# A change to a kernel

A Trainium2 kernel in raw Bass. Each change is traced through the code before it is run; then its result is given, and at the end why.

## The inputs

From the reference program:

~~~python
kernel_name = 'mk_xattn_ffn_d4_seqx_r4_8c924f'
~~~

The reference program's inputs, by name, type and shape:

~~~text
x: float32 [2, 1024, 256]
ctx_1024: float32 [2, 77, 256]
mask_BxS2_bf0: bool [2, 77]
mask_Bx1xSxS2_fk0: float32 [2, 1, 1024, 77]
L0_xattn_Wq: float32 [256, 256]
L0_xattn_bq: float32 [256]
L0_xattn_Wk: float32 [256, 256]
L0_xattn_bk: float32 [256]
L0_xattn_Wv: float32 [256, 256]
L0_xattn_bv: float32 [256]
L0_xattn_Wo: float32 [256, 256]
L0_xattn_bo: float32 [256]
L0_ffn_kernel: bfloat16 [256, 256]
L0_ffn_input_scale: float32 [1]
L0_ffn_kernel_scale: float32 [1]
L0_ffn_bias: bfloat16 [256]
L1_xattn_Wq: float32 [1024, 256]
L1_xattn_Wk: float32 [1024, 256]
L1_xattn_Wv: float32 [1024, 256]
L1_xattn_Wu: float32 [256, 1024]
L1_xattn_bu: float32 [256]
L1_xattn_qn_w: float32 [64]
L1_xattn_qn_b: float32 [64]
L1_xattn_kn_w: float32 [64]
L1_xattn_kn_b: float32 [64]
L1_ffn_router_w: float32 [8, 256]
L1_ffn_w1: float32 [8, 1024, 256]
L1_ffn_w2: float32 [8, 256, 1024]
L2_xattn_w1: float32 [256, 1024]
L2_xattn_b1: float32 [1024]
L2_xattn_w2: float32 [1024, 256]
L2_xattn_b2: float32 [256]
L2_xattn_g1: float32 [256]
L2_xattn_beta1: float32 [256]
L2_xattn_g2: float32 [256]
L2_xattn_beta2: float32 [256]
L2_xattn_g3: float32 [256]
L2_xattn_beta3: float32 [256]
L2_ffn_wg: float32 [256, 8]
L2_ffn_w1: float32 [8, 256, 512]
L2_ffn_w3: float32 [8, 256, 512]
L2_ffn_w2: float32 [8, 512, 256]
L3_xattn_Wq: float32 [256, 256]
L3_xattn_bq: float32 [256]
L3_xattn_Wk: float32 [256, 256]
L3_xattn_bk: float32 [256]
L3_xattn_Wv: float32 [256, 256]
L3_xattn_bv: float32 [256]
L3_xattn_Wo: float32 [256, 256]
L3_xattn_bo: float32 [256]
L3_ffn_clip_x: float32 [1]
L3_ffn_clip_down: float32 [1]
L3_ffn_w_gate: float32 [704, 256]
L3_ffn_w_up: float32 [704, 256]
L3_ffn_w_down: float32 [256, 704]
~~~

## The kernel

This version passes the check below. Parts that the changes do not touch are left out, as marked.

~~~python
from contextlib import ExitStack
import concourse.bass as bass
from concourse import mybir
F32 = mybir.dt.float32
F32R = mybir.dt.float32r
BF16 = mybir.dt.bfloat16
I32 = mybir.dt.int32
U8 = mybir.dt.uint8
ALU = mybir.AluOpType
ACT = mybir.ActivationFunctionType
AX = mybir.AxisListType
RMAX = bass.bass_isa.ReduceOp.max
P = 128
D = 256
KC = D // P
T = 2048
NT = T // P
# ... lines 18 to 20 left out
NG = NT // G
# ... lines 22 to 28 left out
EPS = 1e-5
E = 8
# ... lines 31 to 39 left out
    def __init__(self, nc, ctx, i):
        def sb(name, shape, dt=F32):
            return ctx.enter_context(nc.sbuf_tensor("ww_" + name, shape, dt))
        self.nc, self.i = nc, i
        sem = Semaphores(nc, ctx, "ww_")
        self.wq, self.wk, self.wv = (sb(n, [P, KC, WC * P]) for n in ("wq", "wk", "wv"))
        self.wq_hi, self.wq_lo = sb("wq_hi", [P, KC, WC * P], F32R), sb("wq_lo", [P, KC, WC * P], F32R)
        self.wo, self.cols, self.bo = sb("wo", [P, WC, D]), sb("cols", [P, 4]), sb("bo", [1, D])
        self.mean = sb("mean", [P, 2, KC, H])
        self.qk_loaded, self.rest_loaded, self.chain_sem = sem("qk_loaded"), sem("rest_loaded"), sem("chain")
        self.rest = 0
# ... lines 51 to 57 left out
        self.rest = 48
# ... lines 59 to 72 left out
        part = weights[step % 4 // 2][:, step % 2, :] if step < 4 else weights[(step - 1) % 4 // 2][:, (step - 1) % 2, :]
# ... lines 74 to 90 left out
    scale, width = WIDE ** -0.5, 2 * KEYS
    with ExitStack() as ctx:
        def sb(name, shape, dt=F32):
            return ctx.enter_context(nc.sbuf_tensor("L1_" + name, shape, dt))
        sem = Semaphores(nc, ctx, "L1_")
# ... lines 96 to 101 left out
        qnb, first = sb("qnb", [P, P]), sb("first", [1, P])
        krstd, ktmp, kvar = sb("krstd", [H, CK]), sb("ktmp", [H, CK]), sb("kvar", [H, CK])
        st, mv, pad = sb("st", [P, NT, 6]), sb("mv", [P, NT, 2]), sb("pad", [P, 1])
        var, rstd, tmp = sb("var", [P, NT]), sb("rstd", [P, NT]), sb("tmp", [P, NT])
# ... lines 106 to 110 left out
        mx, den = sb("mx", [P, 3, H]), sb("den", [P, 3, H])
# ... lines 112 to 114 left out
        ps = ctx.enter_context(nc.psum_tensor("L1_ps", [P, 8, BANK], F32))
# ... lines 116 to 118 left out
        cleared, value_psum, value_ready = sem("cleared"), sem("value_psum"), sem("value_ready")
# ... lines 120 to 124 left out
        exp_ready, recip_ready, probs_ready = sem("exp_ready"), sem("recip_ready"), sem("probs_ready")
# ... lines 126 to 143 left out
        place = {job: r for r, job in enumerate(ring)}
# ... lines 145 to 570 left out
    def __init__(self, tag, wq, wk, wv, wo, bo, bq, bk, bv, mask, mask_is_bool, beside=None):
        self.tag, self.wq, self.wk, self.wv, self.wo, self.bo = tag, wq, wk, wv, wo, bo
        self.bq, self.bk, self.bv = bq, bk, bv
        self.mask, self.mask_is_bool, self.beside = mask, mask_is_bool, beside
        self.scale = 16 ** -0.5
class Chain:
    def __init__(self, eng, sem, base=0, pad=None):
        self.eng, self.sem, self.base, self.pad, self.n = eng, sem, base, pad, 0
    def __call__(self, ins):
        ins.then_inc(self.sem, 1)
        self.n += 1
    def wait(self):
        if not isinstance(self.base, int) or self.base + self.n:
            self.eng.wait_ge(self.sem, self.base + self.n)
    def wait_apart(self):
        self.wait()
        self(self.eng.memset(self.pad, 0.0))
def spread(ap, axis, shape):
    return ap.unsqueeze(axis).broadcast_to(shape)
class Semaphores:
    def __init__(self, nc, ctx, tag):
        self.nc, self.tag, self.held = nc, tag, []
        ctx.callback(self.clear)
# ... lines 594 to 605 left out
def inverse_sqrt(nc, chain, v, r, t):
    chain(nc.vector.tensor_scalar(t.bitcast(I32), v.bitcast(I32), 1, None, ALU.logical_shift_right))
    chain.wait()
    chain(nc.vector.tensor_scalar(r.bitcast(I32), t.bitcast(I32), -1.0, float(0x5F3759DF), ALU.mult, ALU.add))
    for _ in range(3):
        chain.wait()
        chain(nc.vector.tensor_tensor(t, r, r, ALU.mult))
        chain.wait()
        chain(nc.vector.scalar_tensor_tensor(out=t, in0=t, scalar=-0.5, in1=v, op0=ALU.mult, op1=ALU.mult))
        chain.wait()
        chain(nc.vector.scalar_tensor_tensor(out=r, in0=t, scalar=1.5, in1=r, op0=ALU.add, op1=ALU.mult))
class Norm:
    STEPS = G + 3 + RSQRT_STEPS
    def __init__(self, nc, ctx, tag):
        def sb(name, shape):
            return ctx.enter_context(nc.sbuf_tensor(tag + name, shape, F32))
        self.nc = nc
        self.st, self.mv, self.pad = sb("st", [P, G, 6]), sb("mv", [P, G, 2]), sb("pad", [P, 1])
        self.var, self.rstd, self.tmp = sb("var", [P, G]), sb("rstd", [P, G]), sb("tmp", [P, G])
# ... lines 625 to 642 left out
    lo = c * width // P * P
# ... lines 644 to 657 left out
def fp8_product(nc, k, i):
    with ExitStack() as ctx:
        def sb(name, shape, dt=F32):
            return ctx.enter_context(nc.sbuf_tensor("f8_" + name, shape, dt))
        sem = Semaphores(nc, ctx, "f8_")
# ... lines 663 to 670 left out
        ident = sb("ident", [P, P], BF16)
        st, mv, pad = sb("st", [P, NT, 6]), sb("mv", [P, NT, 2]), sb("pad", [P, 1])
        var, rstd, tmp = sb("var", [P, NT]), sb("rstd", [P, NT]), sb("tmp", [P, NT])
# ... lines 674 to 811 left out
def route(nc, k, tag, hT, router, probs):
    with ExitStack() as ctx:
        def sb(name, shape, dt=F32):
            return ctx.enter_context(nc.sbuf_tensor(tag + name, shape, dt))
        sem = Semaphores(nc, ctx, tag)
# ... lines 817 to 820 left out
        den = sb("rden", [P, NT])
        ps_t = ctx.enter_context(nc.psum_tensor(tag + "ps_rt", [P, KC, GT], F32))
        ps_l = ctx.enter_context(nc.psum_tensor(tag + "ps_rl", [P, NT * E], F32))
# ... lines 824 to 826 left out
        hT_ready, hg_ready, hi_ready = sem("r_hT_ready"), sem("r_hg_ready"), sem("r_hi_ready")
        logits_group, logits_psum = sem("r_logits_group"), sem("r_logits_psum")
        max_ready, shifted, exp_ready, chain_sem = sem("r_max"), sem("r_shifted"), sem("r_exp"), sem("r_chain")
# ... lines 830 to 888 left out
ROWS = T + 2 * P
TILE = 2 * P
TILES = 2 * T // TILE + E - 1
SLOTS = 2 * TILES
LOADS = 2
def top2_experts(nc, k, i):
    with ExitStack() as ctx:
        def sb(name, shape, dt=F32):
            return ctx.enter_context(nc.sbuf_tensor("t2_" + name, shape, dt))
        sem = Semaphores(nc, ctx, "t2_")
        rows = nc.dram_tensor("t2_rows", (ROWS, D), F32, kind="Internal").ap()
        total = nc.dram_tensor("t2_total", (ROWS, D), F32, kind="Internal").ap()
        ps = ctx.enter_context(nc.psum_tensor("t2_ps", [P, 8, BANK], F32))
        experts = sb("experts", [P, TILES], I32)
        index = sb("index", [P, SLOTS], I32)
# ... lines 904 to 1097 left out
def dispatch_to_tiles(nc, k, i, ctx, sem, ps, rows, total, experts, index, slot_gate, experts_ready, index_ready,
                      rows_stored):
    def sb(name, shape, dt=F32):
        return ctx.enter_context(nc.sbuf_tensor("t2d_" + name, shape, dt))
    PAIRS = 2 * NT
# ... lines 1103 to 1105 left out
    probs = sb("probs", [P, NT, E])
    mx, den = sb("mx", [P, NT]), sb("den", [P, NT])
    st, mv = sb("st", [P, NT, 6]), sb("mv", [P, NT, 2])
    var, rstd, tmp, pad = sb("var", [P, NT]), sb("rstd", [P, NT]), sb("tmp", [P, NT]), sb("pad", [P, 1])
    empty = sb("empty", [P, 2, D])
    before8, before, ones = sb("before8", [P, E, E]), sb("before", [P, P]), sb("ones", [P, P], BF16)
    before_b = sb("before_b", [P, P], BF16)
    more, same = sb("more", [P, NT, E * E]), sb("same", [P, NT, E * E])
    rank, sel, picked = sb("rank", [P, NT * E]), sb("sel", [P, NT, E]), sb("picked", [P, (NT + 1) * E], BF16)
    lanes, places, tiles_i = sb("lanes", [P, P]), sb("places", [P, SLOTS]), sb("tiles_i", [P, TILES])
    token, spare = sb("token", [P, NT]), sb("spare", [P, SLOTS])
    count = sb("count", [P, E], I32)
    tiles, first, last = sb("tiles", [P, E]), sb("first", [P, E]), sb("last", [P, E])
    tri, past, expert = sb("tri", [P, E, E]), sb("past", [P, TILES, E]), sb("expert", [P, TILES])
    slot = sb("slot", [P, NT, E])
    pair, both = sb("pair", [P, 2, NT]), sb("both", [P, NT])
    own, gate = sb("own", [P, 2, NT, E]), sb("gate", [P, 2, NT])
    at, hi_i, lo_i = sb("at", [P, PAIRS], I32), sb("hi_i", [P, PAIRS], I32), sb("lo_i", [P, PAIRS], I32)
    hi, lo = sb("hi", [P, PAIRS]), sb("lo", [P, PAIRS])
# ... lines 1125 to 1127 left out
    loaded, h_ready, hT_psum, hT_ready = sem("d_loaded"), sem("d_h_ready"), sem("d_hT_psum"), sem("d_hT_ready")
    logits_psum, shifted, exp_ready = sem("d_logits"), sem("d_shifted"), sem("d_exp")
    iota_ready, cleared = sem("d_iota"), sem("d_cleared")
    picked_ready, order_psum = sem("d_picked"), sem("d_order")
    lane_ready, slots_psum = sem("d_lane"), sem("d_slots")
    chain_sem = sem("d_chain")
    PARTS = 4
    with nc.Block() as block:
        ps_l = ps[:, 4, 0:NT * E]
        ps_o = ps[:, 5, 0:(NT + 1) * E]
# ... lines 1138 to 1151 left out
        def _(pool):
# ... lines 1153 to 1161 left out
            nc.gpsimd.iota(spare[:], [[0, TILES], [P, 2]], base=T + 1, channel_multiplier=1,
                           allow_small_or_imprecise_dtypes=True).then_inc(iota_ready, 1)
        @block.scalar
        def _(act):
# ... lines 1166 to 1169 left out
            nc.scalar.activation(probs[:], probs[:], ACT.Exp).then_inc(exp_ready, 1)
        @block.tensor
        def _(pe):
            def turn(g):
                if g >= 2:
                    pe.wait_ge(hT_ready, g - 1)
# ... lines 1176 to 1184 left out
            for g in range(NG):
                if g + 1 < NG:
                    turn(g + 1)
                pe.wait_ge(hT_ready, g + 1)
# ... lines 1189 to 1207 left out
        def _(dve):
            chain = Chain(dve, chain_sem, 0, pad[:])
# ... lines 1210 to 1229 left out
            wide = [P, NT, E]
            chain(nc.vector.tensor_reduce(mx[:], logits, AX.X, ALU.max))
            chain.wait()
            nc.vector.tensor_tensor(probs[:], logits, spread(mx[:], 2, wide), ALU.subtract).then_inc(shifted, 1)
# ... lines 1234 to 1240 left out
            shape = [P, NT, E, E]
# ... lines 1242 to 1258 left out
            dve.wait_ge(iota_ready, 5)
# ... lines 1260 to 1278 left out
            nc.vector.tensor_scalar(experts[:], expert[:], float(E - 1), None, ALU.min).then_inc(experts_ready, 1)
# ... lines 1280 to 1290 left out
            four = [P, 2, NT, E]
# ... lines 1292 to 1312 left out
            part = PAIRS // PARTS
            for q in range(PARTS):
                ms = slice(q * part, (q + 1) * part)
                nc.vector.tensor_tensor(lane[:, ms, :], spread(lanes[:], 1, [P, part, P]), spread(lo[:, ms], 2, [P, part, P]),
                                        ALU.is_equal).then_inc(lane_ready, 1)
# ... lines 1318 to 1331 left out
BT = NT // B
# ... lines 1333 to 1339 left out
def transformer_block(nc, k, i):
    scale = float(D) ** -0.5
    with ExitStack() as ctx:
        def sb(name, shape, dt=F32):
            return ctx.enter_context(nc.sbuf_tensor("tb_" + name, shape, dt))
        sem = Semaphores(nc, ctx, "tb_")
# ... lines 1346 to 1350 left out
        after = sb("after", [P, P])
# ... lines 1352 to 1362 left out
        mx, nmx, den = sb("mx", [P, 2 * G]), sb("nmx", [P, 2 * G]), sb("den", [P, 2 * G])
        rden = sb("rden", [P, 2 * G])
        ps = ctx.enter_context(nc.psum_tensor("tb_ps", [P, 8, BANK], F32))
# ... lines 1366 to 1381 left out
        def place(q):
# ... lines 1383 to 1393 left out
        def _(pe):
# ... lines 1395 to 1398 left out
            done = {s_taken: 0, c_taken: 0, f_taken: 0}
# ... lines 1400 to 1411 left out
            def attend_self(q):
# ... lines 1413 to 1415 left out
                def scores(u):
# ... lines 1417 to 1420 left out
                    for lo in range(0, keys, BANK):
                        hi = min(keys, lo + BANK)
# ... lines 1423 to 1450 left out
            def turn(q, y, ready, psum_sem):
                pe.wait_ge(y0T_ready, len(normed))
                pe.wait_ge(ready, q + 1)
# ... lines 1454 to 1458 left out
            def attend_context(q):
# ... lines 1460 to 1468 left out
                for u in range(G):
# ... lines 1470 to 1472 left out
                    nc.tensor.transpose(ps[0:KEYS, 4 + u % 2, u // 2 * P:u // 2 * P + P],
                                        pc[:, u, :], k.ident[:]).then_inc(cT_psum, 1)
# ... lines 1475 to 1508 left out
        def _(act):
# ... lines 1510 to 1513 left out
            def attend_self(q):
                b, t0 = place(q)
                n0 = q * G
                def exp(u):
# ... lines 1518 to 1520 left out
                    nc.scalar.activation(p[:, u, 0:keys], src, ACT.Exp, bias=nmx[:, u:u + 1], scale=scale,
                                         accum_out=den[:, u:u + 1]).then_inc(s_exp, 1)
# ... lines 1523 to 1531 left out
            def attend_context(q):
# ... lines 1533 to 1535 left out
                for u in range(G):
                    act.wait_ge(c_max, n0 + u + 1)
                    nc.scalar.activation(pc[:, u, :], ps[:, u, 0:KEYS], ACT.Exp, bias=nmx[:, G + u:G + u + 1],
                                         scale=scale, accum_out=den[:, G + u:G + u + 1]).then_inc(c_exp, 1)
# ... lines 1540 to 1553 left out
        def _(pool):
            chain = Chain(pool, pool_chain)
            def scale_shift(q, y, normed, which, ready):
                own = y[:, q % B]
# ... lines 1558 to 1560 left out
                nc.gpsimd.tensor_tensor(own, own, spread(affine[:, which + 1, :], 1, [P, G, D]), ALU.add
                                        ).then_inc(ready, 1)
                pool.wait_ge(ready, q + 1)
# ... lines 1564 to 1571 left out
            def feed(q):
                b, t0 = place(q)
                scale_shift(q, y3, y3n_ready, 4, y3_ready)
                own = k.x[:, b * BT + t0:b * BT + t0 + G, :]
                nc.gpsimd.tensor_tensor(own, own, y3[:, b], ALU.add).then_inc(x_added, 1)
# ... lines 1577 to 1579 left out
        def _(dve):
# ... lines 1581 to 1585 left out
            def sums_free():
                for ready, groups in normed.items():
                    dve.wait_ge(ready, groups * G)
# ... lines 1589 to 1591 left out
            def attend_self(q):
                b, t0 = place(q)
                n0 = q * G
                def maximum(u):
# ... lines 1596 to 1598 left out
                    own = row[:, t * P:(t + 1) * P]
# ... lines 1600 to 1620 left out
            def attend_context(q):
# ... lines 1622 to 1630 left out
                for u in range(G):
                    c = G + u
                    dve.wait_ge(c_out, n0 + u + 1)
                    chain(nc.vector.reciprocal(rden[:, c:c + 1], den[:, c:c + 1]))
# ... lines 1635 to 1654 left out
CAPACITY = 1024
CHID = 512
CHC = CHID // P
BIT_PAIRS = 15
VALUES = 3
# ... lines 1660 to 1666 stand in the diff
    h = sb("h", [P, NT, D])
    hT = sb("hT", [P, 2, KC, GT])
    rw = sb("rw", [P, KC, E])
    probs = sb("probs", [P, NT, E])
    mx, den = sb("mx", [P, NT]), sb("den", [P, NT])
    st, mv = sb("st", [P, NT, 6]), sb("mv", [P, NT, 2])
# ... lines 1673 to 1713 stand in the diff
                act.wait_ge(hT_psum, g + 1)
                nc.scalar.copy(hT[:, g % 2], ps[:, 2 * (g % 2):2 * (g % 2) + 2, :]).then_inc(hT_ready, 1)
            act.wait_ge(shifted, 1)
            nc.scalar.activation(probs[:], probs[:], ACT.Exp).then_inc(exp_ready, 1)
        @block.tensor
        def _(pe):
            def turn(g):
                if g >= 2:
                    pe.wait_ge(hT_ready, g - 1)
                for u in range(G):
                    t = g * G + u
                    pe.wait_ge(h_ready, t + 1)
                    for kc in range(KC):
                        ins = nc.tensor.transpose(ps[:, 2 * (g % 2) + kc, u * P:(u + 1) * P],
                                                  h[:, t, kc * P:(kc + 1) * P], k.ident[:])
# ... lines 1729 to 1731 left out
            for g in range(NG):
                if g + 1 < NG:
                    turn(g + 1)
                pe.wait_ge(hT_ready, g + 1)
                for u in range(G):
                    t = g * G + u
                    for kc in range(KC):
# ... lines 1739 to 1747 stand in the diff
                    ins = nc.tensor.matmul(out[:, d * E:TE], ones_b[:], marks[:, 0:TE - d * E],
                                           start=False, stop=(d == NT - 1))
                ins.then_inc(done, 1)
            pe.wait_ge(marks_ready, 1)
            nc.tensor.matmul(ps_c[:, 0:E], ones[:], count[:], start=True, stop=True)
            earlier(ps_r, same_b, ranks_psum)
            pe.wait_ge(picked_ready, 1)
            earlier(ps_o, picked, order_psum)
# ... lines 1756 to 1772 stand in the diff
            dve.wait_ge(loaded, 32)
# ... lines 1774 to 1784 stand in the diff
            chain(nc.vector.tensor_reduce(mx[:], logits, AX.X, ALU.max))
            chain.wait()
            nc.vector.tensor_tensor(probs[:], logits, spread(mx[:], 2, wide), ALU.subtract).then_inc(shifted, 1)
            dve.wait_ge(exp_ready, 1)
            chain(nc.vector.tensor_reduce(den[:], probs[:], AX.X, ALU.add))
# ... lines 1790 to 1824 stand in the diff
            chain.wait()
# ... lines 1826 to 1833 stand in the diff
            chain.wait()
            chain(nc.vector.tensor_tensor(s2[:], rest[:], s1[:], ALU.subtract))
            dve.wait_ge(ranks_psum, 1)
            chain(nc.vector.tensor_scalar(need[:], ps_c[:, 0:E], -1.0, float(CAPACITY), ALU.mult, ALU.add))
            chain.wait()
            chain(nc.vector.tensor_tensor(rank[:], ps_r.rearrange("p (t e) -> p t e", e=E), spread(need[:], 1, wide),
                                          ALU.is_lt))
            chain.wait()
            chain(nc.vector.tensor_tensor(same[:], same[:], rank[:].rearrange("p t e -> p (t e)"), ALU.mult))
            chain.wait()
            chain(nc.vector.tensor_tensor(more[:], more[:], same[:], ALU.add))
            chain.wait()
# ... lines 1846 to 1874 stand in the diff
def choice_experts(nc, k, i):
    with ExitStack() as ctx:
        def sb(name, shape, dt=F32):
            return ctx.enter_context(nc.sbuf_tensor("ch_" + name, shape, dt))
        sem = Semaphores(nc, ctx, "ch_")
        rows = nc.dram_tensor("ch_rows", (T, D), F32, kind="Internal").ap()
        total = nc.dram_tensor("ch_total", (T, D), F32, kind="Internal").ap()
        ps = ctx.enter_context(nc.psum_tensor("ch_ps", [P, 8, BANK], F32))
        lo = sb("lo", [P, E, NT])
        place = sb("place", [P, NT, E, MARKS, CSLOTS], BF16)
        index, score = sb("index", [P, E, CSLOTS], I32), sb("score", [P, E, CSLOTS])
        lanes = sb("lanes", [P, P])
# ... lines 1887 to 1894 stand in the diff
        marks, number = sb("marks", [P, MARKS, CSLOTS]), sb("number", [P, CSLOTS])
        hg = sb("hg", [P, 3, G, D])
        hT_hi, hT_lo = sb("hT_hi", [P, 2, KC, GT], F32R), sb("hT_lo", [P, 2, KC, GT], F32R)
        silu, hid = sb("silu", [P, 2, GT]), sb("hid", [P, 2, GT])
# ... lines 1899 to 1907 left out
        w_hi_ready = [sem(f"w_hi_ready{m}") for m in range(3)]
        w_lo_ready = [sem(f"w_lo_ready{m}") for m in range(3)]
        lanes_ready, lane_ready, slots_psum, index_ready = sem("lanes"), sem("lane_ready"), sem("slots"), sem("index_ready")
# ... lines 1911 to 1914 left out
        gu_psum, silu_ready, hid_ready = sem("gu_psum"), sem("silu_ready"), sem("hid_ready")
        hid_hi_ready, hid_lo_ready = sem("hid_hi_ready"), sem("hid_lo_ready")
        y_psum, y_ready = sem("y_psum"), sem("y_ready")
        chain_sem = sem("chain")
# ... lines 1919 to 1930 stand in the diff
            sp.wait_ge(restored, 16)
        @block.gpsimd
        def _(pool):
            def at(s, u):
                return bass.IndirectOffsetOnAxis(ap=index[:, s // TURNS, s % TURNS * G + u:s % TURNS * G + u + 1], axis=0)
            def gather(s):
# ... lines 1937 to 1939 left out
                for u in range(G):
                    nc.gpsimd.indirect_dma_start(out=hg[:, s % 3, u, :], out_offset=None, in_=rows, in_offset=at(s, u)
                                                 ).then_inc(gathered[s % 3], 16)
            def add(s):
                for half in range(2):
# ... lines 1945 to 1948 left out
                    for u in (2 * half, 2 * half + 1):
                        nc.gpsimd.indirect_dma_start(out=total, out_offset=at(s, u), in_=y[:, s % 2, u, :], in_offset=None,
                                                     compute_op=ALU.add).then_inc(added[s % 2], 16)
            nc.gpsimd.iota(lanes[:], [[1, P]], base=0, channel_multiplier=0, allow_small_or_imprecise_dtypes=True
                           ).then_inc(lanes_ready, 1)
            pool.wait_ge(choice_stored, 32)
# ... lines 1955 to 1960 left out
                    add(s - 1)
            add(GROUPS - 1)
        @block.tensor
# ... lines 1964 to 1969 stand in the diff
                    ins = nc.tensor.matmul(ps_t(0)[:, 0:MARKS * CSLOTS], lane[:, e % 2, t, :],
                                           place[:, t, e].rearrange("p v s -> p (v s)"), start=(t == 0), stop=(t == NT - 1))
                ins.then_inc(slots_psum, 1)
            def turn(s):
# ... lines 1974 to 1977 left out
                for u in range(G):
                    for kc in range(KC):
                        ins = nc.tensor.transpose(ps_t(kc)[:, u * P:(u + 1) * P], hg[:, s % 3, u, kc * P:(kc + 1) * P],
                                                  k.ident[:])
                ins.then_inc(hT_psum, 1)
            def layer1(s):
                e, n = s // TURNS, s // TURNS % 2
                pe.wait_ge(hT_lo_ready, s + 1)
                for m in range(2):
                    pe.wait_ge(w_lo_ready[m], e + 1)
                for c in range(CHC):
# ... lines 1989 to 1991 left out
                    cs = slice(c * P, (c + 1) * P)
                    for m, out in enumerate(ps_gu(q)):
# ... lines 1994 to 1998 left out
            def layer2(s):
                e, n = s // TURNS, s // TURNS % 2
                pe.wait_ge(w_lo_ready[2], e + 1)
# ... lines 2002 to 2012 left out
            pe.wait_ge(value_ready, 1)
# ... lines 2014 to 2026 left out
        def _(act):
            def weight_hi(e, m):
                act.wait_ge(w_loaded[m], 16 * (e + 1))
# ... lines 2030 to 2034 left out
                nc.scalar.copy(w_hi[e % 2][m][:], w_in[m][:]).then_inc(w_hi_ready[m], 1)
# ... lines 2036 to 2040 left out
            def hid_round(q):
                act.wait_ge(hid_ready, q + 1)
                if q >= 2 * CHC:
# ... lines 2044 to 2051 stand in the diff
                    q = s * CHC + c
                    act.wait_ge(gu_psum, q + 1)
                    if q >= 2:
                        act.wait_ge(hid_ready, q - 1)
# ... lines 2056 to 2066 left out
        def _(dve):
            chain = Chain(dve, chain_sem)
            def one_hot(e):
                if e >= 2:
                    dve.wait_ge(slots_psum, e - 1)
                nc.vector.tensor_tensor(lane[:, e % 2], spread(lanes[:], 1, [P, NT, P]), spread(lo[:, e, :], 2, [P, NT, P]),
                                        ALU.is_equal).then_inc(lane_ready, 1)
            def table(e):
                dve.wait_ge(slots_psum, e + 1)
                chain(nc.vector.tensor_copy(marks[:].rearrange("p v s -> p (v s)"), ps_t(0)[:, 0:MARKS * CSLOTS]))
# ... lines 2077 to 2081 left out
                chain(nc.vector.tensor_tensor(score[:, e, :], score[:, e, :], marks[:, 2, :], ALU.add))
                chain(nc.vector.tensor_scalar(index[:, e, :], number[:], float(T - 1), None, ALU.min))
                chain.wait()
                dve.sem_inc(index_ready, 1)
            def routed(s):
                dve.wait_ge(gathered[s % 3], 16 * G * (s // 3 + 1))
                own = hg[:, s % 3]
                nc.vector.tensor_tensor(own, own, spread(score[:, s // TURNS, s % TURNS * G:(s % TURNS + 1) * G], 2,
# ... lines 2090 to 2094 left out
            def weight_lo(e, m):
                dve.wait_ge(w_hi_ready[m], e + 1)
                nc.vector.tensor_tensor(w_lo[e % 2][m][:], w_in[m][:], w_hi[e % 2][m][:].bitcast(F32), ALU.subtract
                                        ).then_inc(w_lo_ready[m], 1)
# ... lines 2099 to 2101 left out
                                        hid_hi[:, q // CHC % 2, q % CHC, :].bitcast(F32), ALU.subtract
                                        ).then_inc(hid_lo_ready, 1)
            def take_output(s, half):
                dve.wait_ge(y_psum, 2 * s + half + 1)
# ... lines 2106 to 2115 stand in the diff
            rows_lo(0)
            table(1)
            routed(1)
            for s in range(GROUPS):
# ... lines 2120 to 2147 left out
IC = -(-IH // P)
# ... lines 2149 to 2157 left out
def int8_feed_forward(nc, k, i):
    with ExitStack() as ctx:
        def sb(name, shape, dt=F32):
            return ctx.enter_context(nc.sbuf_tensor("q8_" + name, shape, dt))
# ... lines 2162 to 2180 left out
        sem = Semaphores(nc, ctx, "q8_")
# ... lines 2182 to 2185 left out
        y_psum, y_taken, chain_sem = sem("y_psum"), sem("y_taken"), sem("chain")
# ... lines 2187 to 2215 left out
        def _(act):
            with act.Fori(0, NG) as g:
                for c in range(IC):
                    act.wait_ge(g_psum, g * IC + c + 1)
                    act.wait_ge(hh_ready, 2 + g * IC + c - 1)
                    nc.scalar.activation(silu[:, c % 2, :], ps_g[:, c % 2, :], ACT.Silu,
                                         scale=w_scale[:, 0, c:c + 1]).then_inc(silu_ready, 1)
            act.wait_ge(inverse_ready, 1)
            for g in range(NG):
# ... lines 2225 to 2228 left out
                for c in range(IC):
# ... lines 2230 to 2233 left out
                    nc.scalar.activation(hq[:, g % 2, c, :], v, ACT.Copy, bias=-ROUNDER).then_inc(hq_ready, 1)
# ... lines 2235 to 2240 left out
        def _(dve):
            chain = Chain(dve, chain_sem)
# ... lines 2243 to 2246 left out
            with dve.Fori(0, NG) as g:
                loop = Chain(dve, chain_sem, chain.n + g * 2 * IC)
# ... lines 2249 to 2260 left out
            flat = peaks[:].rearrange("p m c g -> p m (c g)")
# ... lines 2262 to 2286 left out
def quantize_inputs(nc, k, i, wgT, wuT, wdT, w_scale, d_scale, d_row, clip, xqT, x_scale, x_inverse):
    with ExitStack() as ctx:
        def sb(name, shape, dt=F32):
            return ctx.enter_context(nc.sbuf_tensor("qi_" + name, shape, dt))
# ... lines 2291 to 2296 left out
        ident = sb("ident", [P, P], BF16)
# ... lines 2298 to 2300 left out
        ps_r = ctx.enter_context(nc.psum_tensor("qi_ps_r", [P, BANK], F32))
        norm = Norm(nc, ctx, "qi_")
        sem = Semaphores(nc, ctx, "qi_")
# ... lines 2304 to 2306 left out
        row_psum, chain_sem, cleared = sem("row_psum"), sem("chain"), sem("cleared")
# ... lines 2308 to 2335 left out
        def _(act):
# ... lines 2337 to 2348 left out
            nc.scalar.activation(hf, hf, ACT.Copy, scale=x_inverse[:, 0:1], bias=ROUNDER).then_inc(x_rounded, 1)
# ... lines 2350 to 2377 left out
        def _(dve):
            with dve.Fori(0, NG) as g:
                chain = Chain(dve, chain_sem, g * Norm.STEPS, norm.pad[:])
                norm(chain, lambda u: k.x[:, bass.ds(g * G + u, 1), :], lambda u: h[:, bass.ds(g * G + u, 1), :],
                     h_ready)
            chain = Chain(dve, chain_sem)
# ... lines 2384 to 2432 left out
BANDS = 4
HEAD = 17
def row_statistics(nc, chain, dve, x, tiles, st, mv, var, rstd, tmp):
    for t in tiles:
        chain(nc.vector.bn_stats(st[:, t, :], x[:, t, :]))
    chain.wait_apart()
    for t in tiles:
        ins = nc.vector.bn_aggr(mv[:, t, :], st[:, t, :])
    chain(ins)
    chain.wait()
    ts = slice(tiles[0], tiles[-1] + 1)
    chain(nc.vector.tensor_scalar(var[:, ts], mv[:, ts, 1], EPS, None, ALU.add))
    chain.wait()
    inverse_sqrt(nc, chain, var[:, ts], rstd[:, ts], tmp[:, ts])
    chain.wait()
def narrow_attention(nc, k, a):
    hd, width = 16, 8 * KEYS
    with ExitStack() as ctx:
        def sb(name, shape, dt=F32):
            return ctx.enter_context(nc.sbuf_tensor(a.tag + name, shape, dt))
        sem = Semaphores(nc, ctx, a.tag)
# ... lines 2454 to 2462 left out
        st, mv, pad = sb("st", [P, NT, 6]), sb("mv", [P, NT, 2]), sb("pad", [P, 1])
        var, rstd, tmp = sb("var", [P, NT]), sb("rstd", [P, NT]), sb("tmp", [P, NT])
# ... lines 2465 to 2473 left out
        ps = ctx.enter_context(nc.psum_tensor(a.tag + "ps", [P, 8, BANK], F32))
# ... lines 2475 to 2478 left out
        h_ready, hT_psum, hT_ready = sem("h_ready"), sem("hT_psum"), sem("hT_ready")
# ... lines 2480 to 2492 left out
        def ps_o():
# ... lines 2494 to 2517 left out
        def _(pe):
            def turn_rows(g):
                if g:
                    pe.wait_ge(hT_ready, g)
# ... lines 2522 to 2535 left out
            def queries(g):
                pe.wait_ge(hT_ready, g + 1)
# ... lines 2538 to 2562 left out
            def scores(n):
# ... lines 2564 to 2566 left out
                for c in range(HC16):
                    for j in range(BANDS):
                        ds = slice(j * P // BANDS, (j + 1) * P // BANDS)
                        at = (c * BANDS + j) * 2 * KEYS
# ... lines 2571 to 2574 left out
            def turn_probs(n, lo, hi):
                flat = s[:, n % G].rearrange("p h n -> p (h n)")
# ... lines 2577 to 2800 left out
def program(nc, i, out):
    k = Shared()
    with ExitStack() as ctx:
        def sb(name, shape, dt=F32):
            return ctx.enter_context(nc.sbuf_tensor(name, shape, dt))
        k.x = sb("x", [P, NT, D])
        k.ident = sb("ident", [P, P])
# ... lines 2808 to 2817 left out
        early = ctx.enter_context(ExitStack())
        wide = WideWeights(nc, early, i)
# ... lines 2820 to 2884 left out
~~~

## The check

Each version is built for the chip and then run in the instruction-level simulator with its race detector on. The run must end, and the outputs must be finite and agree with the reference within bounds. A version can fail by a data race, a semaphore race, a deadlock, NaN or inf, wrong values, a read of memory that it has not written, or a refusal by the build. The simulator fills memory that was never written with NaN and refuses most reads of bytes that still belong to an earlier tile. The race detector takes semaphore waits and drains, with what follows from them, as order. Queue order serves between TensorE's matmuls and transposes, except in the row-tile case below; on another engine it does not order a compute instruction's write after an earlier compute instruction's read, whatever the distance. It also counts as data races, when nothing orders them, two engines on one PSUM bank and 32-partition quadrant, reads included; two matmuls from different row tiles of one tiling mode into one bank and quadrant; and two Pool instructions in which different Q7 cores both read or both write the same 16 partitions, the cores being counted from each operand's start partition. A wait on an engine's compute instruction covers its earlier compute instructions. Most reads of SBUF or PSUM bytes last written under another tensor's name are refused, padding included.

## Change 1, to the kernel above

~~~diff
--- before.py
+++ after.py
@@ -1660,7 +1660,47 @@
 CSLOTS = CAPACITY // P
 MARKS = 5
 TURNS = 2
-def choose_tokens(nc, k, i, ctx, sem, ps, rows, total, lo, place, index, score, value_ready, choice_stored):
+class ChoiceMarks:
+    CUT = (0, 2, 8)
+    def __init__(self, nc, sb, sem, place):
+        self.nc, self.place = nc, place
+        self.hi, self.here = sb("hi", [P, NT, E]), sb("here", [P, NT, E, CSLOTS])
+        self.s0, self.s1, self.s2 = (sb(n, [P, NT * E], BF16) for n in ("s0", "s1", "s2"))
+        self.eighth, self.tile_no, self.lane_no = sb("eighth", [P, CSLOTS]), sb("tile_no", [P, NT]), sb("lane_no", [P, 1])
+        self.here_ready, self.scores_ready, self.lanes_ready = sem("here_ready"), sem("scores_ready"), sem("mark_lanes")
+    def iotas(self, done):
+        nc = self.nc
+        nc.gpsimd.iota(self.eighth[:], [[1, CSLOTS]], base=0, channel_multiplier=0, allow_small_or_imprecise_dtypes=True
+                       ).then_inc(done, 1)
+        nc.gpsimd.iota(self.tile_no[:], [[1, NT]], base=0, channel_multiplier=0, allow_small_or_imprecise_dtypes=True
+                       ).then_inc(done, 1)
+        nc.gpsimd.iota(self.lane_no[:], [[0, 1]], base=0, channel_multiplier=1, allow_small_or_imprecise_dtypes=True
+                       ).then_inc(done, 1)
+    def fill(self, dve, part):
+        nc, es = self.nc, slice(self.CUT[part], self.CUT[part + 1])
+        n = es.stop - es.start
+        shape = [P, NT, n, CSLOTS]
+        here = self.here[:, :, es, :]
+        nc.vector.tensor_tensor(here, spread(spread(self.eighth[:], 1, [P, n, CSLOTS]), 1, shape),
+                                spread(self.hi[:, :, es], 3, shape), ALU.is_equal).then_inc(self.here_ready, 1)
+        dve.wait_ge(self.here_ready, part + 1)
+        for m, s in enumerate((self.s0, self.s1, self.s2)):
+            nc.vector.tensor_tensor(self.place[:, :, es, m, :], here,
+                                    spread(s[:].rearrange("p (t e) -> p t e", e=E)[:, :, es], 3, shape), ALU.mult
+                                    ).then_inc(self.scores_ready, 1)
+        nc.vector.tensor_tensor(self.place[:, :, es, 3, :], here, spread(spread(self.tile_no[:], 2, [P, NT, n]), 3, shape),
+                                ALU.mult).then_inc(self.scores_ready, 1)
+    def lanes(self, act, part):
+        es = slice(self.CUT[part], self.CUT[part + 1])
+        act.wait_ge(self.here_ready, part + 1)
+        self.nc.scalar.activation(self.place[:, :, es, 4, :], self.here[:, :, es, :], ACT.Copy, scale=self.lane_no[:, 0:1]
+                                  ).then_inc(self.lanes_ready, 1)
+    def ready(self, pe, e):
+        part = 0 if e < self.CUT[1] else 1
+        pe.wait_ge(self.scores_ready, 4 * (part + 1))
+        pe.wait_ge(self.lanes_ready, part + 1)
+def choose_tokens(nc, k, i, ctx, sem, ps, rows, total, lo, place, index, score, value_ready, choice_stored, marks_of,
+                  first_loads):
     def sb(name, shape, dt=F32):
         return ctx.enter_context(nc.sbuf_tensor("ct_" + name, shape, dt))
     TE = NT * E
@@ -1673,41 +1713,39 @@
     var, rstd, tmp, pad = sb("var", [P, NT]), sb("rstd", [P, NT]), sb("tmp", [P, NT]), sb("pad", [P, 1])
     ones, before = sb("ones", [P, P]), sb("before", [P, P])
     ones_b, before_b = sb("ones_b", [P, P], BF16), sb("before_b", [P, P], BF16)
-    pair, bit_f, thr = sb("pair", [P, VALUES, E], I32), sb("bit_f", [P, 1]), sb("thr", [P, E], I32)
-    cand, kept = sb("cand", [P, VALUES, E], I32), sb("kept", [P, E], I32)
-    passed = sb("passed", [P, VALUES, E])
-    hit, counts = sb("hit", [P, VALUES, E, NT]), sb("counts", [P, VALUES * E])
+    lane_probs, hit = sb("lane_probs", [P, P]), sb("hit", [P, P])
+    apart, own = sb("apart", [P, P], I32), sb("own", [P, P])
+    pair, cand, thr = sb("pair", [P, VALUES + 1], I32), sb("cand", [P, VALUES + 1]), sb("thr", [P, 1])
+    counts, passed, thr_wide = sb("counts", [P, VALUES + 1]), sb("passed", [P, VALUES + 1]), sb("thr_wide", [P, P])
     count, need = sb("count", [P, E]), sb("need", [P, E])
     same, same_b, more = sb("same", [P, TE]), sb("same_b", [P, TE], BF16), sb("more", [P, TE])
     rank, picked = sb("rank", [P, NT, E]), sb("picked", [P, TE], BF16)
-    slot, at, hi_i, lo_i = sb("slot", [P, TE]), sb("at", [P, TE], I32), sb("hi_i", [P, TE], I32), sb("lo_i", [P, TE], I32)
-    hi = sb("hi", [P, NT, E])
-    s0, s1, s2, rest = sb("s0", [P, TE], BF16), sb("s1", [P, TE], BF16), sb("s2", [P, TE], BF16), sb("rest", [P, TE])
-    eighth, tile_no, lane_no = sb("eighth", [P, CSLOTS]), sb("tile_no", [P, NT]), sb("lane_no", [P, 1])
-    here = sb("here", [P, NT, E, CSLOTS])
+    at, hi_i, lo_i = sb("at", [P, TE], I32), sb("hi_i", [P, TE], I32), sb("lo_i", [P, TE], I32)
+    beyond, rest = sb("beyond", [P, TE]), sb("rest", [P, TE])
+    hi, s0, s1, s2 = marks_of.hi, marks_of.s0, marks_of.s1, marks_of.s2
     loaded, h_ready, hT_psum, hT_ready = sem("c_loaded"), sem("c_h_ready"), sem("c_hT_psum"), sem("c_hT_ready")
     logits_psum, shifted, exp_ready = sem("c_logits"), sem("c_shifted"), sem("c_exp")
     count_ready, total_ready, marks_ready, ranks_psum = sem("c_count"), sem("c_total"), sem("c_marks"), sem("c_ranks")
+    probs_ready, turned_psum, thr_ready, limit_psum = sem("c_probs"), sem("c_turned"), sem("c_thr"), sem("c_limit")
     picked_ready, order_psum, iota_ready = sem("c_picked"), sem("c_order"), sem("c_iota")
     chain_sem = sem("c_chain")
     with nc.Block() as block:
-        ps_l, ps_c, ps_r, ps_o = ps[:, 4, 0:TE], ps[:, 5, 0:VALUES * E], ps[:, 6, 0:TE], ps[:, 7, 0:TE]
+        ps_l, ps_c, ps_r, ps_o = ps[:, 4, 0:TE], ps[:, 5, 0:E], ps[:, 6, 0:TE], ps[:, 7, 0:TE]
+        ps_p, ps_m = ps[:, 0, 0:P], ps[:, 1, 0:P]
         @block.sync
         def _(sp):
             sp.dma_start(rw[:], i["L2_ffn_wg"].rearrange("(c p) e -> p c e", p=P)).then_inc(loaded, 16)
             sp.dma_start(before[:], i["before128"]).then_inc(loaded, 16)
             sp.dma_start(total.rearrange("(t p) d -> p t d", p=P), k.x[:]).then_inc(choice_stored, 16)
+            first_loads(sp)
             sp.wait_ge(h_ready, NT)
             sp.dma_start(rows.rearrange("(t p) d -> p t d", p=P), h[:]).then_inc(choice_stored, 16)
             sp.wait_ge(choice_stored, 32)
         @block.gpsimd
         def _(pool):
-            nc.gpsimd.iota(eighth[:], [[1, CSLOTS]], base=0, channel_multiplier=0, allow_small_or_imprecise_dtypes=True
+            nc.gpsimd.iota(apart[:], [[E - 1, P]], base=0, channel_multiplier=1, allow_small_or_imprecise_dtypes=True
                            ).then_inc(iota_ready, 1)
-            nc.gpsimd.iota(tile_no[:], [[1, NT]], base=0, channel_multiplier=0, allow_small_or_imprecise_dtypes=True
-                           ).then_inc(iota_ready, 1)
-            nc.gpsimd.iota(lane_no[:], [[0, 1]], base=0, channel_multiplier=1, allow_small_or_imprecise_dtypes=True
-                           ).then_inc(iota_ready, 1)
+            marks_of.iotas(iota_ready)
         @block.scalar
         def _(act):
             for g in range(NG):
@@ -1739,9 +1777,14 @@
                         ins = nc.tensor.matmul(ps_l[:, t * E:(t + 1) * E], hT[:, g % 2, kc, u * P:(u + 1) * P],
                                                rw[:, kc, :], start=(kc == 0), stop=(kc == KC - 1))
             ins.then_inc(logits_psum, 1)
-            with pe.Fori(0, BIT_PAIRS) as step:
-                pe.wait_ge(count_ready, step + 1)
-                nc.tensor.matmul(ps_c, ones[:], counts[:], start=True, stop=True).then_inc(total_ready, 1)
+            pe.wait_ge(hT_ready, NG)
+            pe.wait_ge(probs_ready, 1)
+            nc.tensor.transpose(ps_p, probs[:].rearrange("p t e -> p (t e)"), k.ident[:]).then_inc(turned_psum, 1)
+            for step in range(BIT_PAIRS):
+                pe.wait_ge(count_ready, VALUES * (step + 1))
+                nc.tensor.matmul(ps_c[:, 0:VALUES + 1], own[:], counts[:], start=True, stop=True).then_inc(total_ready, 1)
+            pe.wait_ge(thr_ready, 1)
+            nc.tensor.transpose(ps_m, thr_wide[:], k.ident[:]).then_inc(limit_psum, 1)
             def earlier(out, marks, done):
                 nc.tensor.matmul(out, before_b[:], marks[:], start=True, stop=False)
                 for d in range(1, NT):
@@ -1756,17 +1799,7 @@
         @block.vector
         def _(dve):
             chain = Chain(dve, chain_sem, 0, pad[:])
-            for t in range(NT):
-                chain(nc.vector.bn_stats(st[:, t, :], k.x[:, t, :]))
-            chain.wait_apart()
-            for t in range(NT):
-                ins = nc.vector.bn_aggr(mv[:, t, :], st[:, t, :])
-            chain(ins)
-            chain.wait()
-            chain(nc.vector.tensor_scalar(var[:], mv[:, :, 1], EPS, None, ALU.add))
-            chain.wait()
-            inverse_sqrt(nc, chain, var[:], rstd[:], tmp[:])
-            chain.wait()
+            row_statistics(nc, chain, dve, k.x, range(NT), st, mv, var, rstd, tmp)
             for t in range(NT):
                 nc.vector.tensor_scalar(h[:, t, :], k.x[:, t, :], mv[:, t, 0:1], rstd[:, t:t + 1],
                                         ALU.subtract, ALU.mult).then_inc(h_ready, 1)
@@ -1774,11 +1807,15 @@
             chain(nc.vector.tensor_copy(before_b[:], before[:]))
             chain(nc.vector.memset(ones[:], 1.0))
             chain(nc.vector.memset(ones_b[:], 1.0))
+            dve.wait_ge(iota_ready, 1)
+            chain(nc.vector.tensor_scalar(apart[:], apart[:], E - 1, None, ALU.bitwise_and))
+            chain.wait()
+            chain(nc.vector.tensor_scalar(own[:], apart[:], 0, None, ALU.is_equal))
             low = 1 << (2 * BIT_PAIRS - 2)
-            for v in range(VALUES):
-                chain(nc.vector.memset(pair[:, v, :], (v + 1) * low))
-            chain(nc.vector.memset(bit_f[:], float(low)))
-            chain(nc.vector.memset(thr[:], 0))
+            for v in range(VALUES + 1):
+                chain(nc.vector.memset(pair[:, v:v + 1], v * low))
+            chain(nc.vector.memset(counts[:, 0:1], float(P)))
+            chain(nc.vector.memset(thr[:], 0.0))
             dve.wait_ge(logits_psum, 1)
             logits = ps_l.rearrange("p (t e) -> p t e", e=E)
             wide = [P, NT, E]
@@ -1790,35 +1827,29 @@
             chain.wait()
             chain(nc.vector.reciprocal(den[:], den[:]))
             chain.wait()
-            chain(nc.vector.tensor_tensor(probs[:], probs[:], spread(den[:], 2, wide), ALU.mult))
-            chain.wait()
-            by_expert = probs[:].rearrange("p t e -> p e t")
-            shape = [P, VALUES, E, NT]
-            first, per = chain.n, 6
-            with dve.Fori(0, BIT_PAIRS) as step:
-                loop = Chain(dve, chain_sem, first + step * per)
-                loop(nc.vector.tensor_tensor(cand[:], spread(thr[:], 1, [P, VALUES, E]), pair[:], ALU.bitwise_or))
-                loop.wait()
-                loop(nc.vector.tensor_tensor(hit[:], spread(by_expert, 1, shape), spread(cand[:].bitcast(F32), 3, shape),
-                                             ALU.is_ge))
-                loop.wait()
-                nc.vector.tensor_reduce(counts[:], hit[:].rearrange("p v e t -> p (v e) t"), AX.X, ALU.add
-                                        ).then_inc(count_ready, 1)
+            nc.vector.tensor_tensor(probs[:], probs[:], spread(den[:], 2, wide), ALU.mult).then_inc(probs_ready, 1)
+            dve.wait_ge(turned_psum, 1)
+            chain(nc.vector.tensor_copy(lane_probs[:], ps_p))
+            for step in range(BIT_PAIRS):
+                chain.wait()
+                chain(nc.vector.tensor_tensor(cand[:].bitcast(I32), thr[:].bitcast(I32).broadcast_to([P, VALUES + 1]),
+                                              pair[:], ALU.bitwise_or))
+                chain.wait()
+                for v in range(VALUES):
+                    nc.vector.tensor_scalar(hit[:], lane_probs[:], cand[:, v + 1:v + 2], None, ALU.is_ge, ALU.add,
+                                            accum_out=counts[:, v + 1:v + 2]).then_inc(count_ready, 1)
+                chain(nc.vector.tensor_scalar(pair[:], pair[:], 2, None, ALU.logical_shift_right))
                 dve.wait_ge(total_ready, step + 1)
-                loop(nc.vector.tensor_scalar(passed[:].rearrange("p v e -> p (v e)"), ps_c,
-                                             float(CAPACITY), bit_f[:, 0:1], ALU.is_ge, ALU.mult))
-                loop.wait()
-                with nc.allow_low_precision(reason="a sum below 2 ** 30 of few bits, exact in float32 and as an integer"):
-                    loop(nc.vector.tensor_reduce(kept[:], passed[:].rearrange("p v e -> p e v"), AX.X, ALU.add))
-                loop.wait()
-                loop(nc.vector.tensor_tensor(thr[:], thr[:], kept[:], ALU.bitwise_or))
-                nc.vector.tensor_scalar(pair[:], pair[:], 2, None, ALU.logical_shift_right)
-                loop(nc.vector.tensor_scalar(bit_f[:], bit_f[:], 0.25, None, ALU.mult))
-                loop.wait()
-                assert loop.n == per
-            chain.n += per * BIT_PAIRS
+                chain(nc.vector.scalar_tensor_tensor(out=passed[:], in0=ps_c[:, 0:VALUES + 1], scalar=float(CAPACITY),
+                                                     in1=cand[:], op0=ALU.is_ge, op1=ALU.mult))
+                chain.wait()
+                chain(nc.vector.tensor_reduce(thr[:], passed[:], AX.X, ALU.max))
+            chain.wait()
+            nc.vector.tensor_copy(thr_wide[:], thr[:].broadcast_to([P, P])).then_inc(thr_ready, 1)
             flat = probs[:].rearrange("p t e -> p (t e)")
-            limit = spread(thr[:].bitcast(F32), 1, wide)
+            limit = ps_m.rearrange("p (t e) -> p t e", e=E)
+            chain(nc.vector.tensor_copy(s0[:], flat))
+            dve.wait_ge(limit_psum, 1)
             chain(nc.vector.tensor_tensor(more[:].rearrange("p (t e) -> p t e", e=E), probs[:], limit, ALU.is_gt))
             chain(nc.vector.tensor_tensor(same[:].rearrange("p (t e) -> p t e", e=E), probs[:], limit, ALU.is_equal))
             chain(nc.vector.tensor_tensor(same_b[:].rearrange("p (t e) -> p t e", e=E), probs[:], limit, ALU.is_equal))
@@ -1826,8 +1857,6 @@
             chain(nc.vector.tensor_reduce(count[:], more[:].rearrange("p (t e) -> p e t", e=E), AX.X, ALU.add))
             chain.wait()
             dve.sem_inc(marks_ready, 1)
-            chain(nc.vector.tensor_copy(s0[:], flat))
-            chain.wait()
             chain(nc.vector.tensor_tensor(rest[:], flat, s0[:], ALU.subtract))
             chain.wait()
             chain(nc.vector.tensor_copy(s1[:], rest[:]))
@@ -1846,29 +1875,17 @@
             chain(nc.vector.tensor_copy(picked[:], more[:]))
             chain.wait()
             dve.sem_inc(picked_ready, 1)
+            chain(nc.vector.tensor_scalar(beyond[:], more[:], -float(2 * T), float(2 * T), ALU.mult, ALU.add))
+            chain.wait()
             dve.wait_ge(order_psum, 1)
-            chain(nc.vector.tensor_scalar(at[:], ps_o, 0.0, None, ALU.add))
+            chain(nc.vector.tensor_tensor(at[:], ps_o, beyond[:], ALU.add))
             chain.wait()
             chain(nc.vector.tensor_scalar(hi_i[:], at[:], 7, None, ALU.logical_shift_right))
             chain(nc.vector.tensor_scalar(lo_i[:], at[:], P - 1, None, ALU.bitwise_and))
             chain.wait()
             chain(nc.vector.tensor_copy(hi[:].rearrange("p t e -> p (t e)"), hi_i[:]))
             chain(nc.vector.tensor_copy(lo[:].rearrange("p e t -> p t e"), lo_i[:].rearrange("p (t e) -> p t e", e=E)))
-            dve.wait_ge(iota_ready, 3)
-            chain.wait()
-            four = [P, NT, E, CSLOTS]
-            chain(nc.vector.tensor_tensor(here[:], spread(spread(eighth[:], 1, [P, E, CSLOTS]), 1, four),
-                                          spread(hi[:], 3, four), ALU.is_equal))
-            chain.wait()
-            chain(nc.vector.tensor_tensor(here[:], here[:], spread(more[:].rearrange("p (t e) -> p t e", e=E), 3, four),
-                                          ALU.mult))
-            chain.wait()
-            for m, s in enumerate((s0, s1, s2)):
-                chain(nc.vector.tensor_tensor(place[:, :, :, m, :], here[:],
-                                              spread(s[:].rearrange("p (t e) -> p t e", e=E), 3, four), ALU.mult))
-            chain(nc.vector.tensor_tensor(place[:, :, :, 3, :], here[:],
-                                          spread(spread(tile_no[:], 2, [P, NT, E]), 3, four), ALU.mult))
-            chain(nc.vector.tensor_scalar(place[:, :, :, 4, :], here[:], lane_no[:, 0:1], None, ALU.mult))
+            dve.wait_ge(iota_ready, 4)
             chain.wait()
             dve.wait_ge(choice_stored, 32)
             dve.sem_inc(value_ready, 1)
@@ -1887,8 +1904,16 @@
         w_in = [sb(f"w_in{m}", shape) for m, shape in enumerate(([P, KC, CHID], [P, KC, CHID], [P, CHC, D]))]
         value_ready, choice_stored = sem("value_ready"), sem("choice_stored")
         w_loaded = [sem(f"w_loaded{m}") for m in range(3)]
+        marks_of = ChoiceMarks(nc, sb, sem, place)
+        def load_weights(sp, e):
+            for m, name in enumerate(("L2_ffn_w1", "L2_ffn_w3", "L2_ffn_w2")):
+                if e:
+                    sp.wait_ge(w_hi_ready[m], e)
+                    sp.wait_ge(w_lo_ready[m], e)
+                sp.dma_start(w_in[m][:], i[name][e].rearrange("(c p) j -> p c j", p=P)).then_inc(w_loaded[m], 16)
         with ExitStack() as early:
-            choose_tokens(nc, k, i, early, sem, ps, rows, total, lo, place, index, score, value_ready, choice_stored)
+            choose_tokens(nc, k, i, early, sem, ps, rows, total, lo, place, index, score, value_ready, choice_stored,
+                          marks_of, lambda sp: load_weights(sp, 0))
         w_hi, w_lo = [[[sb(f"w{m}_{part}{n}", w_in[m].shape, F32R) for m in range(3)] for n in range(2)]
                       for part in ("hi", "lo")]
         lane = sb("lane", [P, 2, NT, P], BF16)
@@ -1919,12 +1944,8 @@
         block = ctx.enter_context(nc.Block())
         @block.sync
         def _(sp):
-            for e in range(E):
-                for m, name in enumerate(("L2_ffn_w1", "L2_ffn_w3", "L2_ffn_w2")):
-                    if e:
-                        sp.wait_ge(w_hi_ready[m], e)
-                        sp.wait_ge(w_lo_ready[m], e)
-                    sp.dma_start(w_in[m][:], i[name][e].rearrange("(c p) j -> p c j", p=P)).then_inc(w_loaded[m], 16)
+            for e in range(1, E):
+                load_weights(sp, e)
             for n in range(2):
                 sp.wait_ge(added[n], 16 * G * (GROUPS // 2))
             sp.dma_start(k.x[:], total.rearrange("(t p) d -> p t d", p=P)).then_inc(restored, 16)
@@ -1964,6 +1985,7 @@
         def _(pe):
             def slots(e):
                 pe.wait_ge(lane_ready, e + 1)
+                marks_of.ready(pe, e)
                 if e:
                     pe.wait_ge(hT_lo_ready, TURNS * (e - 1) + 1)
                 for t in range(NT):
@@ -2044,8 +2066,10 @@
                     act.wait_ge(y_psum, 2 * (q // CHC - 1))
                 nc.scalar.copy(hid_hi[:, q // CHC % 2, q % CHC, :], hid[:, q % 2, :]).then_inc(hid_hi_ready, 1)
             act.wait_ge(value_ready, 1)
+            marks_of.lanes(act, 0)
             for m in range(3):
                 weight_hi(0, m)
+            marks_of.lanes(act, 1)
             rows_hi(0)
             for s in range(GROUPS):
                 for c in range(CHC):
@@ -2106,10 +2130,13 @@
                 if s >= 2:
                     dve.wait_ge(added[s % 2], 16 * G * (s // 2))
                 nc.vector.tensor_copy(y[:, s % 2, 2 * half:2 * half + 2, :], ps_y(half)).then_inc(y_ready, 1)
+            dve.wait_ge(value_ready, 1)
+            marks_of.fill(dve, 0)
             dve.wait_ge(lanes_ready, 1)
             one_hot(0)
             one_hot(1)
             table(0)
+            marks_of.fill(dve, 1)
             for m in range(3):
                 weight_lo(0, m)
             routed(0)
~~~

### Trace

1. Diff inventory.
- `ChoiceMarks` holds `hi`, `here`, `s0..s2`, `eighth`, `tile_no`, `lane_no`. It adds semaphores `here_ready`, `scores_ready`, `mark_lanes`, and splits the `place` fill into experts 0:2 and 2:8.
- `choose_tokens`: new tensors `lane_probs`, `hit`, `apart`, `own`, `cand`, `thr_wide` and others; `ps_p` in bank 0, `ps_m` in bank 1; semaphores `c_probs`, `c_turned`, `c_thr`, `c_limit`; `first_loads(sp)`.
- Pool: one `apart` iota, then three through `iotas`.
- PE: transpose of `probs`, 15 unrolled count matmuls, transpose of `thr_wide`.
- DVE: `row_statistics`, `own`, new search loop, `limit` in PSUM, `s0` earlier, `beyond`, fill removed.
- `choice_experts`: `load_weights`, `marks_of.ready` on PE, `lanes` on ACT, `fill` on DVE.

2. Statistics. `row_statistics` issues the removed instructions and waits in the same order. With `range(NT)`, `ts` is 0:16. It closes with `chain.wait()`.

3. Does `own` group experts properly? `apart[p,j] = p + 7j`, at most 1016. After `bitwise_and` with 7 it is zero exactly where p ≡ j mod 8. The flattened row of transposed `probs` is t*8+e and TE = 128, so `own` sums all 16 tiles of one expert. The DVE waits `iota_ready >= 1`, the first Pool iota, and a `chain.wait()` stands before `own` is formed. `own` is written before any `count_ready` increment, so PE sees it.

4. Search arithmetic. `low = 1<<28`; `pair` is 0, 2^28, 2*2^28, 3*2^28. Column 0 of `counts` is 128.0, so its total is 16*128 = 2048 >= 1024, and candidate 0 (the old `thr`) always survives. The other columns are hits per row over 128 lanes, summed exactly by the matmul. `passed` is cand or 0, and the maximum is the largest surviving candidate. Positive floats order as their bits. Step 0 handles bits 29..28, step 7 bits 15..14, step 14 bits 1..0. Probabilities are at most 1.0 = 0x3F800000, below 2^30. The largest candidate is 0x3FFFFFFF, finite, so a zero product stays zero. The result is the same threshold as before.

5. Search synchronization.
- Step 0: `chain.wait()` covers `lane_probs`, `thr`, `pair` and `counts[:,0:1]`. `cand` is written and waited. Three `tensor_scalar` instructions raise `count_ready` to 3, and PE waits `VALUES * (step + 1)` = 3.
- Step 7: PE waits 24. Step 14: 45, the final value.
- Does the next trip overwrite `cand`, `hit` or `counts` while they are read? The trip starts with a wait on the reduce of `thr`, later on the queue than the `cand` reads; PE's read of `counts` is covered by `total_ready`.
- `ps_c`: PE's next matmul waits increments that follow the `chain.wait()` behind the read of `passed`, so bank 5 never has two engines.
- `pair` is shifted after the wait on the OR that read it.
- The three `hit` writes follow each other with nothing reading `hit`. They are same-queue writes with no read between; the stated detector exception is write after earlier read, which does not occur here.

6. Operand legality. The scalar pointer is fp32 [P,1] beside fp32 input. `scalar_tensor_tensor` takes one PSUM and one SBUF input. The Trainium skill's PSUM page allows one PSUM tensor input to a VectorE instruction; the three `limit` comparisons also have one. `cand` and `thr` are bitcast under their own names. PE writes fp32 to PSUM.

7. Banks 0 and 1. These held the hT transposes read by ACT. PE does `pe.wait_ge(hT_ready, NG)` before `ps_p`, covering all copies. The final `probs` multiply increments `probs_ready`; PE waits it, and DVE waits `turned_psum` before reading. `thr_wide` increments `thr_ready`, PE turns it, DVE waits `limit_psum`. Row te becomes column te on every lane, so `limit` has shape [t,e]. Transposition by identity keeps each value, so equality ties survive.

8. Removed wait after `s0`. `rest = flat - s0` now follows `marks_ready`. The `chain.wait()` just before `dve.sem_inc(marks_ready, 1)` covers the earlier chained `s0` copy. Closed.

9. Is multiplication by `more` lost? `beyond` is 0 for a picked token and 4096 otherwise. An unpicked `at` is >= 4096, so `hi >= 32`, never equal to `eighth` 0..7. Picked slots are 0..1023, giving `hi` 0..7. The mask is preserved. `beyond` is waited before `at`.

10. Early weight load. `load_weights(sp, 0)` touches only `w_in` and `w_loaded`, both allocated beforehand. With e = 0 the later-defined `w_hi_ready` is never evaluated. ACT waits `w_loaded[m] >= 16`; DVE reads `w_in` behind `w_hi_ready`. The second block starts at e = 1 with waits at 1; e = 7 waits 7. Nothing is loaded twice.

11. New fill. `hi`, `s0..s2` are written under their `ch_` names in the first block; `value_ready` follows `chain.wait()` and `iota_ready >= 4`. DVE and ACT both wait `value_ready`. Part 0: `here` → 1, four writes → `scores_ready` 4, ACT → `lanes_ready` 1. PE for e = 0,1 waits 4 and 1; for e = 2..7 waits 8 and 2. All five mark planes of all experts get written before use. ACT writes plane 4 while DVE writes planes 0..3: disjoint elements, and `here` is only read by both. The ACT Copy with a pointer scale gives lane numbers up to 127, exact in BF16.

12. Cycle? ACT does `lanes(0)` before the weight casts, so slots(0) proceeds. DVE: fill(0), one_hot, table(0), fill(1), then weight_lo. ACT's `lanes(1)` needs only fill(1), which needs slots(0). rows_hi(0) follows, then rows_lo(0), then slots(1) through `hT_lo_ready >= 1`, then table(1). No loop. fill(1) also comes after `slots_psum >= 1`.

13. Space. The expert phase gains about 5.4 KiB (`here` 4096, `hi` 512, scores 768, small ones). The printed tensors of that phase come to roughly 178 KiB including it, against about 208 usable. Persisting tensors in omitted lines cannot be added.

14. Weighing. No fault was established. The riskiest new access is PE's read of `place` with ACT and DVE sharing its writing; `marks_of.ready(pe, e)` waits both counters. Remaining doubts are the accumulator form of `tensor_scalar` and the back-to-back `hit` writes. The forecast is a pass.

Verdict before the run: it passes the check (chance of passing: 82 in 100).

### Result

The version failed with a data race.

~~~text
RaceCondition: Single-core race (core 0)
WRITE(ct_hit) without proper synchronization with prior op WRITE(ct_hit) which is DVE instruction #1523, but this WRITE is only synchronized with DVE instructions through #1522.
Prior Instruction I-11741 : DVE TensorScalarPtr wait:S[ch_c_chain]>=46 out=[dt.float32@ct_hit_set:[[128, 128], [1, 128]], dt.float32@ct_counts_set+1:[[4, 128], [1, 1]]] in=[dt.float32@ct_lane_probs_set:[[128, 128], [1, 128]], dt.float32@ct_cand_set+1:[[4, 128], [1, 1]]] op0=AluOpType.is_ge reverse0=False op1=AluOpType.add reverse1=False apply_transpose=False is_tensor_scalar_addr=False is_scalar_tensor_tensor=False is_tensor_tensor_scan=False negate_second_output=False  update:S[ch_c_count]++1
Current Instruction I-11742 : DVE TensorScalarPtr out=[dt.float32@ct_hit_set:[[128, 128], [1, 128]], dt.float32@ct_counts_set+2:[[4, 128], [1, 1]]] in=[dt.float32@ct_lane_probs_set:[[128, 128], [1, 128]], dt.float32@ct_cand_set+2:[[4, 128], [1, 1]]] op0=AluOpType.is_ge reverse0=False op1=AluOpType.add reverse1=False apply_transpose=False is_tensor_scalar_addr=False is_scalar_tensor_tensor=False is_tensor_tensor_scan=False negate_second_output=False  update:S[ch_c_count]++1
~~~

## Trying a fix

The message names two DVE instructions of one trip: I-11741 writes all of `ct_hit` and column 1 of `ct_counts`; I-11742 writes the same `ct_hit` and column 2. The later write is synchronized only through DVE #1522, while the earlier is #1523. The new line `nc.vector.tensor_scalar(hit[:], ...` runs three times under `for v in range(VALUES)` with no wait between, and each rewrites one scratch tile. Step 5 excused this because nothing reads `hit`, but DVE queue order does not order two writes either. The `counts` columns are disjoint. A repair must separate the three outputs or put a wait or an explicit drain between them. One plane of `hit` per candidate needs no extra wait; across trips the waits on the reduce into `thr` already cover earlier writes. No other printed place shows the slip.

~~~diff
--- before.py
+++ after.py
@@ -1714,5 +1714,5 @@
     ones, before = sb("ones", [P, P]), sb("before", [P, P])
     ones_b, before_b = sb("ones_b", [P, P], BF16), sb("before_b", [P, P], BF16)
-    lane_probs, hit = sb("lane_probs", [P, P]), sb("hit", [P, P])
+    lane_probs, hit = sb("lane_probs", [P, P]), sb("hit", [P, VALUES, P])
     apart, own = sb("apart", [P, P], I32), sb("own", [P, P])
     pair, cand, thr = sb("pair", [P, VALUES + 1], I32), sb("cand", [P, VALUES + 1]), sb("thr", [P, 1])
@@ -1837,5 +1837,5 @@
                 chain.wait()
                 for v in range(VALUES):
-                    nc.vector.tensor_scalar(hit[:], lane_probs[:], cand[:, v + 1:v + 2], None, ALU.is_ge, ALU.add,
+                    nc.vector.tensor_scalar(hit[:, v, :], lane_probs[:], cand[:, v + 1:v + 2], None, ALU.is_ge, ALU.add,
                                             accum_out=counts[:, v + 1:v + 2]).then_inc(count_ready, 1)
                 chain(nc.vector.tensor_scalar(pair[:], pair[:], 2, None, ALU.logical_shift_right))
~~~

The three writes of a trip now touch disjoint planes, and the next trip starts behind a wait on the reduce into `thr`, which follows them on the DVE. No count changes. `hit` grows by 1 KiB per partition to 1536 bytes, the size it had before change 1. The remaining risk is a later fault hidden by this one, in the split fill or the accumulator form; the recount of those waits found none. Chance of passing: 85 in 100.

The patched version passed the check.

The pass confirms that separate planes of `hit` cure the reported overlap; the patched version was not run on a chip. No wait was added, so no order beyond the need, and every part of change 1 stays. The price is the 1 KiB per partition that the forecast counted. The same check also accepted the split fill and the accumulator form, which the forecast had left as risks.

## Why change 1 failed

The rule comes from the check: outside TensorE, order needs a wait or a drain, so even a write after a write of the same bytes on the DVE, with neither between them, is a race. In the kernel before the change, one instruction wrote `hit` per trip, between `loop.wait()` lines.

A chip would likely give the same results (not run): no printed line reads `hit`, only the `accum_out` columns, which were already separate.

The trace in hindsight. Step 5 went wrong in its last bullet. It saw the writes and closed the matter with "the stated detector exception is write after earlier read, which does not occur here." That turned one named case into the only case. The check says that the detector "takes semaphore waits and drains" as order and grants queue order only between TensorE instructions. `hit[:]` in three successive instructions, with no `dve.wait_ge` among them, was enough to show the race.

Step 14 listed "the back-to-back `hit` writes" as a doubt, yet step 5 had treated it as closed and the forecast was still a pass. Its other doubt, the accumulator form of `tensor_scalar`, stands unchanged in the patched version, which passed the check.

Step 1 calls `hit` and `cand` new tensors, but the diff removes declarations of both names and declares them again with other shapes. Step 13's figure of roughly 178 KiB for "printed tensors" is given without addends, and some declarations of that phase are left out, so it can be recounted only with sizes read from the uses of those tensors; the growth of about 5.4 KiB recounts correctly as 5476 bytes. The 1016 of step 3, the 2048 of step 4 and the final `count_ready` of 45 in step 5 hold.

To carry over. When two instructions on one engine other than TensorE write the same bytes, for example a throwaway main output beside `accum_out`, look for a wait or a drain between them, or give them separate bytes. This checker reports that write after write even if nothing reads the scratch.
